# A change to a kernel

A Trainium2 kernel in Tile. Each change is traced through the code before it is run; then its result is given, and at the end why.

## The inputs

From the reference program:

~~~python
kernel_name = 'mk_adaln_ffn_d1_seqx_r4_c95fc1'
~~~

The reference program's inputs, by name, type and shape:

~~~text
x: float32 [32, 64, 1024]
itok_B_8_3872: int32 [32]
L0_cond_log_dt: float32 [64]
L0_cond_C: float32 [64, 64, 2]
L0_cond_log_A_real: float32 [64, 64]
L0_cond_A_imag: float32 [64, 64]
L0_cond_D: float32 [64]
L0_ffn_gate_qweight: int32 [128, 2752]
L0_ffn_gate_scales: float16 [8, 2752]
L0_ffn_gate_zeros: int32 [8, 344]
L0_ffn_up_qweight: int32 [128, 2752]
L0_ffn_up_scales: float16 [8, 2752]
L0_ffn_up_zeros: int32 [8, 344]
L0_ffn_down_qweight: int32 [344, 1024]
L0_ffn_down_scales: float16 [22, 1024]
L0_ffn_down_zeros: int32 [22, 128]
~~~

## The kernel

This version passes the check below. Parts that the changes do not touch are left out, as marked.

~~~python
from contextlib import ExitStack, nullcontext
import numpy as np
import concourse.bass as bass
import concourse.tile as tile
from concourse import mybir
from concourse._compat import with_exitstack
F32 = mybir.dt.float32
F16 = mybir.dt.float16
F8 = mybir.dt.float8e4
# ... lines 10 to 15 stand in the diff
PSUM = bass.MemoryType.PSUM
DRAM = bass.MemoryType.DRAM
B, H, L, N = 32, 64, 1024, 64
# ... lines 19 to 31 stand in the diff
LN2_LO = -2.12194440e-4
TWO_PI = 6.283185307179586
EXPM1 = (0.00139338, 0.00836325, 0.04166646, 0.16666577, 0.5, 1.0)
def split_bits(v, *bits):
    parts = []
    for b in bits:
        e = np.floor(np.log2(abs(v)))
        q = 2.0 ** (e - b + 1)
        p = np.floor(v / q) * q
        parts.append(float(p))
        v -= p
    return parts + [float(np.float32(v))]
C1, C2, C3 = split_bits(TWO_PI, 8, 8)
NCONST = 108
def shape_constants():
    c = np.zeros((128, NCONST), np.float32)
    c[:, 0:32] = np.arange(32)
    c[:, 32:64] = 32 * np.arange(32)
# ... lines 50 to 55 stand in the diff
def head_coefficients(nc, side, co, temp, prm, sgn, h0, nh):
    t = lambda n=1: temp([128, n, nh], F32) if n > 1 else temp([128, nh], F32)
    ts, tt, stt = nc.vector.tensor_scalar, nc.vector.tensor_tensor, nc.vector.scalar_tensor_tensor
    gt, gs = side.tensor_tensor, side.tensor_scalar
    hs = slice(h0, h0 + nh)
    wide = lambda a: a.unsqueeze(1).to_broadcast([128, 2, nh])
    def expm1_parts(x):
        n = x.shape[1] if len(x.shape) == 3 else 1
        k, r, q, p2 = t(n), t(n), t(n), t(n)
        ts(k, x, LOG2E, MAGIC, ALU.mult, ALU.add)
        ts(k, k, -MAGIC, None, ALU.add)
        stt(r, k, -LN2_HI, x, ALU.mult, ALU.add)
        stt(r, k, -LN2_LO, r, ALU.mult, ALU.add)
        ts(p2.bitcast(I32), k, 127.0, 8388608.0, ALU.add, ALU.mult)
        ts(q, r, EXPM1[0], None, ALU.mult)
        for c in EXPM1[1:]:
            stt(q, q, c, r, ALU.add, ALU.mult)
        return q, p2
    ex = t(2)
    ts(ex, prm[:, 0:2, hs], -87.0, 88.0, ALU.max, ALU.min)
    q, p2 = expm1_parts(ex)
    stt(ex, q, 1.0, p2, ALU.add, ALU.mult)
# ... lines 78 to 81 left out
    stt(na, ea, -1.0, dt, ALU.mult, ALU.mult)
    tt(w, aim, dt, ALU.mult)
    yield
    ts(wh, w, 1.0 / TWO_PI, MAGIC / 8192.0, ALU.mult, ALU.add)
    ts(wh, wh, -MAGIC / 8192.0, None, ALU.add)
    stt(wl, wh, -C1, w, ALU.mult, ALU.add)
# ... lines 88 to 104 left out
    nc.scalar.activation(sh, fr, AF.Sin, scale=3.1415925)
    nc.scalar.activation(sn, fr, AF.Sin, scale=6.283185)
# ... lines 107 to 135 left out
def decay_tables_wide(nc, pool, co, cst, h0, nh):
# ... lines 137 to 143 left out
    yield [xd[:, h:h + 8] for h in range(0, nh, 8)]
def phase_tables(nc, side, pool, co, cst, h0, nh):
    ts, tt, stt = nc.vector.tensor_scalar, nc.vector.tensor_tensor, nc.vector.scalar_tensor_tensor
    hs = slice(h0, h0 + nh)
    idx = cst[:, 0:64].unsqueeze(1).to_broadcast([128, nh, 64])
    per = lambda a, n: a[:, hs].unsqueeze(2).to_broadcast([128, nh, n])
    t = lambda name, n: pool.tile([128, nh, n], F32, name=name)
    off1, off2 = cst[:, 64:65], cst[:, 65:66]
    ph, pl = t("ph", 64), t("pl", 64)
    tt(ph, per(co["wh"], 64), idx, ALU.mult)
    side.tensor_tensor(pl, per(co["wl"], 64), idx, ALU.mult)
    r1, r2 = t("r1", 64), t("r2", 32)
    ts(r1, ph, off1, MAGIC, ALU.add, ALU.add)
    ts(r2, ph[:, :, 32:], off2, MAGIC, ALU.add, ALU.add)
    stt(r1, r1, MAGIC, ph, ALU.subtract, ALU.subtract)
    stt(r2, r2, MAGIC, ph[:, :, 32:], ALU.subtract, ALU.subtract)
    stt(r1, r1, off1, pl, ALU.subtract, ALU.subtract)
    stt(r2, r2, off2, pl[:, :, 32:], ALU.subtract, ALU.subtract)
    for r in (r1, r2):
        nc.scalar.activation(r, r, AF.Sin, scale=3.1415925)
    for r in (r1, r2):
        sq_op = nc.scalar.activation(r, r, AF.Square, scale=1.4142135623730951)
    return r1, r2, sq_op
def kernel_factors(nc, pool, co, xd, s1, s2, h0, nh):
    tt, stt = nc.vector.tensor_tensor, nc.vector.scalar_tensor_tensor
    per = lambda a: a[:, h0:h0 + nh].unsqueeze(2).to_broadcast([128, nh, 32])
    t = lambda name: pool.tile([128, 8, 32], F32, name=name, bufs=2)[:, :nh, :]
    e1, e2 = t("e1t"), t("e2t")
    stt(e2, s1[:, :, :32], 1.0, xd[:, :, :32], ALU.subtract, ALU.mult)
    stt(e1, s1[:, :, 32:], 1.0, per(co["ab"][:, 0]), ALU.subtract, ALU.mult)
    stt(s2, s2, 1.0, per(co["ab"][:, 1]), ALU.subtract, ALU.mult)
# ... lines 175 to 180 stand in the diff
    def tile(self, shape, dtype, name):
        return self.take(shape, dtype, name)
class Core:
    def __init__(self, ctx, tc, io):
        self.tc, self.nc, self.io = tc, tc.nc, io
        pool = lambda name, **k: ctx.enter_context(tc.tile_pool(name=name, **k))
        self.keep = pool("keep", bufs=1)
# ... lines 188 to 212 stand in the diff
            self.ps[place] = self.ps_stack[place].enter_context(self.tc.tile_pool(
                name=f"ps_{place}_{mode}", bufs=PLACES[place, mode], space=PSUM,
                side="left" if place == "a" else "right"))
            self.ps_mode[place] = mode
    def need(self, *keys):
        while not self.ready.issuperset(keys):
            next(self.unpacking)
    def psum(self, name, place="a"):
        shape = [128, 2 if self.ps_mode[place] == "pair" else 1, 512]
        return self.ps[place].tile(shape, F32, name=name, tag=place)
    def pool_first(self, out, a, b, op):
        with self.tc.high_priority(offset=300):
            self.nc.gpsimd.tensor_tensor(out, a, b, op)
    def dve(self, ns):
        self.lag = max(-LAG_LIMIT, min(LAG_LIMIT, self.lag + ns))
    def act(self, ns):
        self.lag = max(-LAG_LIMIT, min(LAG_LIMIT, self.lag - ns))
    def scratch(self, tiles):
        spaces = [[t.rearrange("p g t -> p (g t)") if len(t.shape) == 3 else t.rearrange("p g k t -> p (g k t)"), 0]
                  for t in tiles]
        def take(shape, dt, name=None):
            n = 1
            for d in shape[1:]:
                n *= d
            size = n * SIZE[dt] // 2
            for sp in spaces:
                if sp[1] + size <= sp[0].shape[1]:
                    v = sp[0][:shape[0], sp[1]:sp[1] + size].bitcast(dt)
                    sp[1] += size
                    if len(shape) == 3:
                        v = v.rearrange("p (a b) -> p a b", b=shape[2])
                    return v
            raise ValueError(name)
        return take
    def after(self, key):
        return self.tc.issue_after(self.marks[key]) if key in self.marks else nullcontext()
    def mark(self, key, inst):
        self.marks[key] = inst.ins
    def load_params(self, take):
        nc, io = self.nc, self.io
        self.prm = take([128, 5, H], F32)
        nc.sync.dma_start(self.prm, io["prm"])
        self.cst = self.keep.tile([128, NCONST], F32, name="cst")
        nc.sync.dma_start(self.cst, io["cst"])
    def load_small(self):
        nc, io, take = self.nc, self.io, self.take
        self.lens = take([128, B], I32)
        nc.sync.dma_start(self.lens, io["lens"])
        self.sgu = take([128, NT, GH], F16)
# ... lines 262 to 267 stand in the diff
        nc.vector.tensor_copy(lf, self.lens)
        self.mask = self.keep.tile([128, 8, B], F32, name="mask")
        nc.vector.tensor_tensor(
            self.mask,
            self.cst[:, 68:76].unsqueeze(2).to_broadcast([128, 8, B]),
            lf.unsqueeze(1).to_broadcast([128, 8, B]),
            ALU.is_lt,
        )
        nc.vector.tensor_scalar(self.mask, self.mask, 1.0 / KSCALE, None, ALU.mult)
    def scale_ratios(self, s16, nt, g, name, last_factor):
        nc, keep = self.nc, self.keep
        ratio = keep.tile([128, nt, g - 1], F32, name=name + "r")
        last = keep.tile([128, nt], F32, name=name + "l")
        s, z = self.take([128, nt, g], F32), self.take([128, nt, g], F32)
        nc.scalar.copy(s, s16)
        for t0, t1, p0, p1, f in last_factor:
            nc.scalar.mul(last[p0:p1, t0:t1], s[p0:p1, t0:t1, g - 1], f)
        nc.vector.tensor_scalar(z, s, 0.0, 2.0 ** -60, ALU.is_equal, ALU.mult)
        nc.vector.tensor_tensor(s, s, z, ALU.add)
        for t0 in range(0, nt, 11):
            t1 = min(nt, t0 + 11)
            nc.vector.reciprocal(z[:, t0:t1], s[:, t0:t1])
        nc.vector.tensor_tensor(ratio, s[:, :, : g - 1], z[:, :, 1:], ALU.mult)
# ... lines 291 to 297 stand in the diff
                             skip_group_check=True)
        kb = pool.tile([32, 2, 8, 32], F16, name="kb", bufs=2)[:, :, :nh, :]
        nc.scalar.activation(kb[:, 0], q, AF.Copy, scale=KSCALE)
        nc.vector.scalar_tensor_tensor(kb[:, 1], q, KSCALE, kb[:, 0], ALU.mult, ALU.subtract)
        for k in range(2):
            (nc.scalar if h0 < 8 else nc.sync).dma_start(
                self.kpad[h0:h0 + nh, k, 128:].rearrange("h (a b) -> a h b", b=32), kb[:, k])
        self.known.update(range(h0, h0 + nh))
    def taps(self, pool, h0):
        if h0 // 16 not in self.dm:
            dm = pool.tile([1, 16, 32], F32, name="dm") if h0 >= 32 else self.take([1, 16, 32], F32)
            self.nc.sync.dma_start(dm, self.io["dpad"][:, h0:h0 + 16, :])
            self.dm[h0 // 16] = dm
    def group(self, pool, h0, nh, xd, tables=None):
        nc, co = self.nc, self.co
        side = nc.vector
        self.taps(pool, h0)
        with self.after("dve" if h0 >= 32 else ("y", 15)):
            s1, s2, sq_op = phase_tables(nc, side, tables or pool, co, self.cst, h0, nh)
        self.mark(("sq", h0), sq_op)
        self.dve(3900)
        self.act(3000)
        yield
        with self.after("dve" if h0 >= 32 else None):
            e1, e2, last = kernel_factors(nc, pool, co, xd[:, h0 % 8:h0 % 8 + nh], s1, s2, h0, nh)
        self.mark(("e", h0), last)
        self.dve(2100)
        self.factors = e1, e2
        yield
        self.make_kernel(pool, e1, e2, h0, nh)
        yield
    def groups(self, pool, tables, starts):
        steps = decay_tables_wide(self.nc, tables, self.co, self.cst, starts[0], 8 * len(starts))
        next(steps)
        for _ in range(4):
            yield
        with self.after("act"):
            xds = next(steps)
        self.act(2000 * len(xds))
        yield
        for h0, xd in zip(starts, xds):
            yield from self.group(pool, h0, 8, xd)
    def conv_fetch(self, k):
        self.raw[k] = [self.take([128, 32 * B], d) for d in (F32, F16, F16)]
        self.us[k] = [r.rearrange("p (c h b) -> p c h b", h=4, b=B) for r in self.raw[k]]
        self.nc.sync.dma_start(self.raw[k][0], self.io["xF"][k])
    def conv_split(self, k, after):
        u, uh, ul = self.us[k]
        with self.after(("sq", after)):
            self.nc.scalar.copy(uh, u)
        with self.after(("e", after)):
            self.nc.vector.tensor_tensor(ul, u, uh, ALU.subtract)
        self.us[k] = uh, ul
    def conv_load(self, h0):
        nc = self.nc
        u = self.cv.tile([128, 8, 4, B], F32, name="u", bufs=1)
        nc.sync.dma_start(u.rearrange("p c h b -> p (c h b)"), self.io["xF"][h0 // 4])
        uh = self.cv.tile([128, 8, 4, B], F16, name="uh")
        ul = self.cv.tile([128, 8, 4, B], F16, name="ul")
        nc.scalar.copy(uh, u)
        self.act(1000)
        nc.vector.tensor_tensor(ul, u, uh, ALU.subtract)
        self.dve(1200)
        return uh, ul
    def toeplitz(self, h):
# ... lines 363 to 369 stand in the diff
            t0 = self.cv.tile([128, 2, L], F16, name="t0", bufs=3)
        self.nc.sync.dma_start(
            t0, bass.AP(self.kpad.tensor, self.kpad.offset + h * 2304 + 1, ap=[[1, 128], [1152, 2], [1, L]])
        )
        return t0
    def conv_head(self, hh):
        nc = self.nc
        h = hh % 16
        for k in range(hh, hh + 4):
            if k // 4 not in self.us and k // 16 == hh // 16:
                self.us[k // 4] = self.conv_load(4 * (k // 4))
        for k in range(hh, hh + (16 if hh < 16 else 3)):
            if k not in self.t0 and k // 16 == hh // 16 and k in self.known:
                self.t0[k] = self.toeplitz(k)
# ... lines 384 to 390 stand in the diff
                nc.tensor.matmul(
                    q[:, d:, h % 2, :], t0[:, lw, 128 * d:128 * d + 128], uu[:, 0:8 - d, h % 4, :],
                    start=(d == 0 and k == 0 and h % 2 == 0), stop=(d == 7 and k == 2 and h % 2 == 1),
                    skip_group_check=True,
                )
            yield
        if h % 2 == 1:
            ts = slice(32 * (h - 1), 32 * (h + 1))
            y = self.cv.tile([128, 8, 2, B], F32, name="y", bufs=2)
# ... lines 400 to 407 stand in the diff
            self.dve(660)
            self.act(570)
# ... lines 410 to 465 stand in the diff
            self.mark("dve", self.nc.vector.tensor_scalar(q, q, col, None, ALU.mult))
        else:
            self.act(220 + 370 * n)
            self.mark("act", self.nc.scalar.activation(q, q, AF.Copy, scale=col))
    def products(self, i, b, v):
        nc = self.nc
        if b == 0:
            hl = self.ihl[:, i]
        else:
            hl = self.fw.tile([128, 2, 512], F16, name="spill", bufs=1)
        nc.scalar.copy(hl[:, 0], v)
        self.act(520)
# ... lines 478 to 514 stand in the diff
            if g < GH - 1:
                self.rescale(q, self.rgu[:, ct, g:g + 1], 2)
                yield
        last = self.lgu[:, ct:ct + 1]
        if ct < 21:
            sg = self.fw.tile([128, 2, 512], F32, name="sg", tag="sg", bufs=2)
            nc.scalar.activation(sg, q, AF.Silu, scale=last)
            self.act(1000)
            self.sg[ct] = sg
        elif ct < 42:
            v = self.fw.tile([128, 2, 512], F32, name="v", bufs=1)
            nc.vector.scalar_tensor_tensor(v, q, last, self.sg.pop(ct - 21), ALU.mult, ALU.mult)
            self.dve(1200)
            for b in range(2):
                self.products(ct - 21, b, v[:, b])
        else:
            sg = self.fw.tile([128, 2, 512], F32, name="sg", tag="sg", bufs=2)
            v = self.fw.tile([128, 2, 512], F32, name="v", bufs=1)
            lo, hi = slice(0, 64), slice(64, 128)
            nc.scalar.activation(sg[hi], q[lo], AF.Silu, scale=last[lo])
            nc.vector.scalar_tensor_tensor(v[hi], q[hi], last[hi], sg[hi], ALU.mult, ALU.mult)
            for b, ic in enumerate(self.ic):
# ... lines 537 to 571 stand in the diff
        xr = pool([128, 2, 512], F32) if callable(pool) else pool.tile([128, 2, 512], F32, name="xr", tag="sg", bufs=2)
# ... lines 573 to 606 stand in the diff
                active.remove(a)
# ... lines 608 to 617 stand in the diff
                while credit[side] >= 1:
                    credit[side] -= 1
                    next(side, None)
@with_exitstack
def tile_ssm_ffn(ctx, tc, io):
    nc = tc.nc
    c = Core(ctx, tc, io)
    keep = c.keep
    def drain(gens):
        for u, ahead in zip(gens, gens[2:] + [None, None]):
            for n, _ in enumerate(u):
# ... lines 629 to 636 stand in the diff
    kg = kg_stack.enter_context(tc.tile_pool(name="kg", bufs=1))
    take = c.scratch(c.x[1])
    c.load_params(take)
    zero = take([H, 2, 128], F16)
    nc.gpsimd.memset(zero, 0.0)
    warm = take([128, 1], F32)
    nc.vector.memset(warm, 0.0)
    nc.scalar.activation(warm, warm, AF.Exp)
    co = c.co = {k: keep.tile([128, H], F32, name=k) for k in ("wh", "wl", "na")}
    co["ab"] = keep.tile([128, 2, H], F32, name="ab")
# ... lines 647 to 652 stand in the diff
    nc.sync.dma_start(c.kpad[:, :, 0:128], zero)
    next(unpacks[0])
    next(unpacks[1])
    for k in range(2, 4):
        c.conv_fetch(k)
    c.taps(kg, 16)
    xd = [decay_tables(nc, kg, co, c.cst, h0) for h0 in (0, 8)]
    next(steps)
    next(steps)
    tables = ScratchPool(take)
# ... lines 663 to 669 stand in the diff
            pass
        for h in range(h0, h0 + 4):
            c.t0[h] = c.toeplitz(h)
        busy(8 - 4 * k)
        c.conv_split(k, h0)
    next(g8)
    next(g8)
    c.masks()
    with c.after(("sq", 8)):
        xd += [decay_tables(nc, kg, co, c.cst, h0) for h0 in (16, 24)]
    tc.no_sync_barrier()
    g16, g24 = (c.group(kg, h0, 8, xd[h0 // 8]) for h0 in (16, 24))
    def ratios_gu():
        c.rgu, c.lgu = c.scale_ratios(c.sgu, NT, GH, "gu", [
            (0, 21, 0, 128, 1.0), (21, 42, 0, 128, 0.0625), (42, 43, 0, 64, 1.0), (42, 43, 64, 128, 0.0625)])
    def ratios_dn():
        c.rdn, c.ldn = c.scale_ratios(c.sdn, GH, GI, "dn", [(0, 8, 0, 128, 16.0)])
    def kernel_8():
        next(g8)
        for k in (2, 3):
            c.conv_split(k, 8)
# ... lines 691 to 698 stand in the diff
    next(g24)
    def second():
        next(g24)
        c.us[4] = c.conv_load(16)
        for _ in range(6):
            yield
        next(g16)
        for h in range(16, 19):
            c.t0[h] = c.toeplitz(h)
        for _ in range(14):
            yield
# ... lines 710 to 716 stand in the diff
    def slowly(gen):
        for _ in gen:
# ... lines 719 to 725 stand in the diff
            c.prm = take([128, 5, H], F32)
            nc.sync.dma_start(c.prm, io["prm"])
            yield from slowly(head_coefficients(nc, nc.vector, co, take, c.prm, c.cst[:, 66:67], 32, 32))
            yield from slowly(c.groups(kg2, ScratchPool(take), (32, 40, 48, 56)))
        for blk in (2, 3):
            yield from c.conv(blk)
    def residuals():
        take = c.scratch(c.x[0])
        c.res = [c.residual(take, n0, 3) for n0 in (0, 2, 4, 6)]
        yield
    late_it = late()
    sides = {
        0: [(unpack_it, RATES["first"][0], False), (second(), RATES["first"][1], True)],
        1: [(unpack_it, RATES["second"], False)],
        2: [(unpack_it, RATES["pairs"], False)],
        3: [(late_it, RATES["late"], False)],
# ... lines 742 to 758 stand in the diff
    A = np.asarray
    xt = A(x).transpose(2, 1, 0)
    C = A(L0_cond_C)
    log_dt = np.broadcast_to(A(L0_cond_log_dt)[None, :], (N, H))
    prm = np.stack([A(L0_cond_log_A_real).T, log_dt, A(L0_cond_A_imag).T, C[:, :, 0].T, C[:, :, 1].T], 1)
    dpad = np.zeros((1, H, 32), np.float32)
# ... lines 765 to 771 stand in the diff
        "prm": np.concatenate([prm, prm], 0),
        "cst": shape_constants(),
        "dpad": dpad,
# ... lines 775 to 784 stand in the diff
    import concourse.bacc as bacc
    from concourse.bass_utils import run_bass_kernel_spmd
    arrays = layout(**inputs)
    nc = bacc.Bacc("TRN2", target_bir_lowering=False, num_devices=1)
    io = {k: nc.dram_tensor(k, v.shape, mybir.dt.from_np(v.dtype), kind="ExternalInput").ap()
          for k, v in arrays.items()}
    io["out"] = nc.dram_tensor("out", (L, H * B), F32, kind="ExternalOutput").ap()
    with tile.TileContext(nc) as tc:
        tile_ssm_ffn(tc, io)
    r = run_bass_kernel_spmd(nc, [arrays], core_ids=[0])
    out = r.results[0]["out"].reshape(L, H, B)
    return np.ascontiguousarray(out.transpose(2, 1, 0))
~~~

## The check

Each version is built for the chip and then run in the instruction-level simulator with its race detector on. The run must end, and the outputs must be finite and agree with the reference within bounds. A version can fail by a data race, a semaphore race, a deadlock, NaN or inf, wrong values, a read of memory that it has not written, or a refusal by the build. The simulator fills memory that was never written with NaN and refuses most reads of bytes that still belong to an earlier tile. Tile gives a tile its slot at its first write; tiles of one tag take their slots in the order in which the code first writes them, while other ready work may be reordered; a deadlock over slots is found when the kernel is built.

## Change 1, to the kernel above

~~~diff
--- before.py
+++ after.py
@@ -10,6 +10,7 @@
 I32 = mybir.dt.int32
 I8 = mybir.dt.int8
 U8 = mybir.dt.uint8
+U16 = mybir.dt.uint16
 AF = mybir.ActivationFunctionType
 ALU = mybir.AluOpType
 SIZE = {F32: 4, I32: 4, F16: 2}
@@ -19,13 +20,12 @@
 INTER = 2752
 GH, GI = 8, 22
 NT = 43
-GU_CHUNKS = [(0, 512), (512, 512), (1024, 512), (1536, 512), (2048, 512), (2560, 192)]
+NI = 21
+PIECE, DPIECE, ZBYTES = 2048, 2816, 66560
 KSCALE = 64.0
-PLACES = {("a", "pair"): 1, ("a", "single"): 2, ("b", "pair"): 3, ("b", "single"): 6}
+PLACES = {("a", "pair"): 1, ("a", "single"): 2, ("b", "pair"): 3}
 MAGIC = 12582912.0
-LOW_NIBBLES = 0x0F0F0F0F
-UNPACK_SPLIT_NS, UNPACK_NIBBLE_NS = 900, 600
-RATES = {"first": (0.06, 2.6), "second": 0.14, "pairs": 0.25, "late": 1.35}
+RATES = {"first": (0.1, 5.2), "second": 0.5, "pairs": 0.45, "late": 2.4}
 LAG_LIMIT = 6000.0
 LOG2E = 1.4426950408889634
 LN2_HI = 0.693359375
@@ -50,6 +50,7 @@
     c[:64, 64], c[64:, 64] = 0.0, -0.25
     c[:64, 65], c[64:, 65] = -0.25, 0.0
     c[:64, 66], c[64:, 66] = 2.0, -2.0
+    c[:, 67] = np.array([0, 4] * 64, np.int32).view(np.float32)
     c[:, 76] = 1.0
     c[:, 68:76] = np.arange(128)[:, None] + 128 * np.arange(8)[None, :]
     return c
@@ -175,6 +176,15 @@
     tt(e1, e1, s2, ALU.add)
     last = tt(e1, e1, xd[:, :, 32:], ALU.mult)
     return e1, e2, last
+class Later:
+    def __init__(self, make, *args):
+        self.make, self.args, self.gen = make, args, None
+    def __iter__(self):
+        return self
+    def __next__(self):
+        if self.gen is None:
+            self.gen = self.make(*self.args)
+        return next(self.gen)
 class ScratchPool:
     def __init__(self, take):
         self.take = take
@@ -188,25 +198,26 @@
         self.cv = pool("cv", bufs=2)
         self.fw = pool("fw", bufs=2)
         self.up_stack = ctx.enter_context(ExitStack())
-        self.up = self.up_stack.enter_context(tc.tile_pool(name="up", bufs=2, side="right"))
+        self.up = self.up_stack.enter_context(tc.tile_pool(name="up", bufs=3, side="right"))
         self.dram = pool("dram", bufs=1, space=DRAM)
         self.ps, self.ps_stack, self.ps_mode = {}, {}, {}
         for place in "ba":
             self.ps_stack[place] = ctx.enter_context(ExitStack())
-            self.banks(place, "single")
+            self.banks(place, "single" if place == "a" else "pair")
         self.lag = 0.0
         self.kpad = self.dram.tile([H, 2, 1152], F16, name="kpad")
         self.dm, self.known, self.ready = {}, set(), set()
         self.marks = {}
         self.sg, self.t0, self.us, self.raw = {}, {}, {}, {}
+        self.passed, self.loaded = {}, {}
         keep = self.keep
-        self.wgu = [[keep.tile([128, GH, min(w, 2688 - w0)], F8, name=f"w{which}{w0}") for w0, w in GU_CHUNKS]
-                    for which in range(2)]
+        self.w = keep.tile([128, NI, 2, GH, 128], F8, name="w")
         self.wmix = keep.tile([128, GH, 128], F8, name="wmix")
         self.x = [[keep.tile([128, 8, 512], F16, name=f"x{k}{b}") for k in "hl"] for b in range(2)]
         self.ihl = keep.tile([128, 21, 2, 512], F16, name="ihl")
         self.ic = [keep.tile([128, 512], F16, name=f"ic{b}") for b in range(2)]
         self.spill = self.dram.tile([21, 128, 2, 512], F16, name="spill")
+        self.zc = self.dram.tile([128, ZBYTES // 128], U8, name="zc")
     def banks(self, place, mode):
         if self.ps_mode.get(place) != mode:
             self.ps_stack[place].close()
@@ -262,6 +273,18 @@
         nc.sync.dma_start(self.sgu, io["sgu"])
         self.sdn = take([128, GH, GI], F16)
         nc.sync.dma_start(self.sdn, io["sdn"])
+    def zero_points(self, take):
+        nc = self.nc
+        ts, stt = nc.vector.tensor_scalar, nc.vector.scalar_tensor_tensor
+        raw = take([128, ZBYTES // 512], I32)
+        nc.sync.dma_start(raw, self.io["zeros"])
+        t = take([128, ZBYTES // 512], I32)
+        lanes, out = raw.bitcast(U16), t.bitcast(U16)
+        ts(out, lanes, 4, 0x0F00, ALU.logical_shift_right, ALU.bitwise_and)
+        ts(lanes, lanes, 0x000F, None, ALU.bitwise_and)
+        nc.vector.tensor_tensor(out, out, lanes, ALU.bitwise_or)
+        ts(out, out, 0x3F3F, None, ALU.bitwise_xor)
+        nc.sync.dma_start(self.zc, t.bitcast(U8))
     def masks(self):
         nc = self.nc
         lf = self.take([128, B], F32)
@@ -291,7 +314,7 @@
         return ratio, last
     def make_kernel(self, pool, e1, e2, h0, nh):
         nc = self.nc
-        q = self.psum("kq")[:32, 0, :32 * nh].rearrange("p (h n) -> p h n", n=32)
+        q = self.psum("kq", "b" if h0 < 16 else "a")[:32, 0, :32 * nh].rearrange("p (h n) -> p h n", n=32)
         nc.tensor.matmul(q, self.cst[0:1, 76:108], self.dm[h0 // 16][:, h0 % 16:h0 % 16 + nh], start=True, stop=False, skip_group_check=True)
         for h in range(nh):
             nc.tensor.matmul(q[:, h, :], e1[:, h, :], e2[:, h, :], start=False, stop=(h == nh - 1),
@@ -363,7 +386,7 @@
         halves = lambda t: t.rearrange("p (k l) -> p k l", k=2)
         if h < 8 or h == 15:
             j = h % 15
-            t0 = halves(self.wgu[j % 2][1 + j // 2].rearrange("p g w -> p (g w)").bitcast(F16))
+            t0 = halves(self.w[:, 5 + 2 * j:7 + 2 * j].rearrange("p i k g w -> p (i k g w)").bitcast(F16))
         elif 11 <= h < 15:
             t0 = halves(self.raw[h - 11][0].bitcast(F16))
         else:
@@ -384,7 +407,7 @@
         uh, ul = self.us[hh // 4]
         t0 = self.t0[hh]
         if h % 2 == 0:
-            self.cq = self.psum("cq", "b" if hh < 16 else "a")[:, 0].rearrange("p (c h b) -> p c h b", h=2, b=B)
+            self.cq = self.psum("cq")[:, 0].rearrange("p (c h b) -> p c h b", h=2, b=B)
         q = self.cq
         for d in range(8):
             for k, (lw, uu) in enumerate(((0, uh), (0, ul), (1, uh))):
@@ -400,8 +423,9 @@
             yv = y.rearrange("p g h b -> p g (h b)")
             xh, xl = self.x[hh // 16 % 2]
             with self.tc.high_priority(offset=100), nullcontext():
-                self.mark(("y", hh), nc.vector.tensor_tensor(
-                    y, q, self.mask.unsqueeze(2).to_broadcast([128, 8, 2, B]), ALU.mult))
+                masked = nc.vector.tensor_tensor(y, q, self.mask.unsqueeze(2).to_broadcast([128, 8, 2, B]), ALU.mult)
+                self.mark(("y", hh), masked)
+                self.mark("dve", masked)
                 nc.scalar.copy(xh[:, :, ts], yv)
                 split = nc.vector if h == 15 else nc.gpsimd
                 split.tensor_tensor(xl[:, :, ts], yv, xh[:, :, ts], ALU.subtract)
@@ -410,56 +434,37 @@
     def conv(self, blk):
         for h in range(16):
             yield from self.conv_head(16 * blk + h)
-    def unpack(self, src, zsrc, dst, rows, w):
-        nc, up = self.nc, self.up
-        ts = nc.vector.tensor_scalar
-        p = up.tile([128, 512], I32, name="upk_p")[:rows, :w]
-        nc.sync.dma_start(p, src)
-        z = up.tile([128, 2, 64], I32, name="upk_z")[:rows, :, :w // 8]
-        nc.sync.dma_start(z[:, 0], zsrc)
-        yield
-        a = up.tile([128, 2, 512], I32, name="upk_a", bufs=1)[:rows, :, :w]
-        m = up.tile([128, 8, 512], F8, name="upk_m")[:rows, :, :w]
+    def unpack(self, dst, src, z0, key):
+        nc = self.nc
+        n = dst.shape[1]
+        raw = dst.bitcast(U8)
+        nc.sync.dma_start(raw, bass.AP(src.tensor, src.offset, ap=[[src.ap[0][0], 64], [0, 2], [1, n]]))
+        z = self.up.tile([128, DPIECE], U8, name="z")[:, :n]
+        nc.sync.dma_start(z, bass.AP(self.zc.tensor, self.zc.offset + z0, ap=[[0, 128], [1, n]]))
+        yield
         with self.after("dve"):
-            ts(z[:, 1], z[:, 0], 4, None, ALU.logical_shift_right)
-            ts(z, z, LOW_NIBBLES, -1, ALU.bitwise_and, ALU.bitwise_xor)
-            ts(a[:, 0], p, LOW_NIBBLES, None, ALU.bitwise_and)
-            ts(a[:, 1], p, 4, LOW_NIBBLES, ALU.logical_shift_right, ALU.bitwise_and)
-        self.dve(UNPACK_SPLIT_NS * w / 512)
-        yield
-        minus = z.bitcast(I8)
-        for j in range(8):
-            q = a[:, j % 2].bitcast(U8).rearrange("p (c e b) -> p e c b", e=2, b=4)[:, :, :, j // 2]
-            out = m[:, j, :].rearrange("p (c e) -> p e c", e=2)
+            nc.vector.tensor_scalar(dst.bitcast(U16), dst.bitcast(U16), self.cst[:, 67:68].bitcast(I32), 0x0F0F,
+                                    ALU.logical_shift_right, ALU.bitwise_and)
+        self.dve(150 + n / 8)
+        cuts = list(range(0, n, 1024)) + [n]
+        for a, b in zip(cuts, cuts[1:]):
+            lanes = dst[:, a:b].bitcast(I32)
+            nc.gpsimd.tensor_tensor(lanes, lanes, z[:, a:b].bitcast(I32), ALU.add)
+        yield
+        for a, b in zip(cuts, cuts[1:]):
             with self.after("dve"):
-                nc.vector.tensor_tensor(out, q, minus, ALU.add, saturate=False)
-            self.dve(UNPACK_NIBBLE_NS * w / 512)
-            if j % 2 == 1 and j < 7:
-                yield
-        nc.sync.dma_start(dst.rearrange("(r j) w -> r j w", j=8), m)
-    def unpack_gu(self, which, w0, w):
-        md = self.dram.tile([L, w], F8, name=f"m{which}{w0}")
-        yield from self.unpack(
-            self.io["qgu"][which, :, w0:w0 + w], self.io["zgu"][which, :, w0 // 8:(w0 + w) // 8], md, 128, w)
-        load = lambda d, a, b: self.nc.sync.dma_start(d, md[:, a:b].rearrange("(g p) w -> p g w", p=128))
-        full = min(w, 2688 - w0)
-        load(self.wgu[which][w0 // 512], 0, full)
-        self.ready.add((which, w0 // 512))
-        if full < w:
-            load(self.wmix[:, :, 64 * which:64 * which + 64], full, w)
-    def unpack_dn(self, i, w0, w):
-        rows = (128, 128, 88)[i]
-        md = self.dram.tile([rows * 8, w], F8, name=f"md{i}_{w0}")
-        yield from self.unpack(
-            self.io["qdn"][128 * i:128 * i + rows, w0:w0 + w],
-            self.io["zdn"][128 * i:128 * i + rows, w0 // 8:(w0 + w) // 8], md, rows, w)
-        ng = rows * 8 // 128
-        wd = self.wd[i][w0 // 512]
-        self.ready.add(("dn", i, w0 // 512))
-        self.nc.sync.dma_start(wd[:, 0:ng], md[:ng * 128, :].rearrange("(g p) w -> p g w", p=128))
-        if i == 2:
-            for half in range(2):
-                self.nc.sync.dma_start(wd[64 * half:64 * half + 64, 5], md[640:704, :])
+                nc.vector.tensor_scalar(dst[:, a:b], raw[:, a:b], -64.0, None, ALU.add, saturate=False)
+            self.dve(150 + (b - a) / 2)
+            if b == n:
+                self.ready.add(key)
+            yield
+    def unpack_gu(self, i):
+        if i < NI:
+            return self.unpack(self.w[:, i].rearrange("p k g w -> p (k g w)"), self.io["qgu"][i], PIECE * i, ("gu", i))
+        return self.unpack(self.wmix.rearrange("p g w -> p (g w)"), self.io["qmix"], PIECE * NI, ("gu", NI))
+    def unpack_dn(self, k, half):
+        return self.unpack(self.wd[k][:, 11 * half:11 * half + 11].rearrange("p g w -> p (g w)"), self.io["qdn"][k, half],
+                           PIECE * NI + 1024 + DPIECE * (2 * k + half), ("dn", k, half))
     def rescale(self, q, col, n=1):
         if self.lag <= 0:
             self.dve(130 + 535 * n)
@@ -478,37 +483,41 @@
         self.pool_first(hl[:, 1], v, hl[:, 0], ALU.subtract)
         if b == 1:
             nc.sync.dma_start(self.spill[i], hl)
-    def gu_one(self, ct, b, place):
-        nc = self.nc
-        q = self.psum("chq", place)[:, 0]
-        cols = slice(128 * (ct % 21), 128 * (ct % 21) + 128)
+    def rescale_two(self, q, cols):
+        if self.lag <= 0:
+            self.dve(1200)
+            self.mark("dve", self.nc.vector.tensor_tensor(q, q, cols.to_broadcast([128, 2, 512]), ALU.mult))
+        else:
+            self.act(1180)
+            for k in range(2):
+                self.mark("act", self.nc.scalar.activation(q[:, k], q[:, k], AF.Copy, scale=cols[:, k]))
+    def gu_one(self, i, b, place):
+        nc = self.nc
+        self.need(("gu", i))
+        q = self.psum("chq", place)
         xh, xl = self.x[b]
         for g in range(GH):
-            lw = self.wgu[ct // 21][0][:, g, cols]
-            nc.tensor.matmul(q, lw, xh[:, g, :], start=(g == 0), stop=False, skip_group_check=True)
-            nc.tensor.matmul(q, lw, xl[:, g, :], start=False, stop=(g == GH - 1), skip_group_check=True)
+            for k in range(2):
+                lw = self.w[:, i, k, g, :]
+                nc.tensor.matmul(q[:, k], lw, xh[:, g, :], start=(g == 0), stop=False, skip_group_check=True)
+                nc.tensor.matmul(q[:, k], lw, xl[:, g, :], start=False, stop=(g == GH - 1), skip_group_check=True)
             if g < GH - 1:
-                self.rescale(q, self.rgu[:, ct, g:g + 1])
+                self.rescale_two(q, self.rgu[:, i:i + NI + 1:NI, g:g + 1])
                 yield
-        last = self.lgu[:, ct:ct + 1]
-        if ct < 21:
-            sg = self.fw.tile([128, 2, 512], F32, name="sg", tag="sg", bufs=2)[:, 0]
-            nc.scalar.activation(sg, q, AF.Silu, scale=last)
-            self.act(580)
-            self.sg[ct] = sg
-        else:
-            v = self.fw.tile([128, 2, 512], F32, name="v", bufs=1)[:, 0]
-            nc.vector.scalar_tensor_tensor(v, q, last, self.sg.pop(ct - 21), ALU.mult, ALU.mult)
-            self.dve(660)
-            self.products(ct - 21, b, v)
+        sg = self.fw.tile([128, 2, 512], F32, name="sg", tag="sg", bufs=2)[:, 0]
+        nc.scalar.activation(sg, q[:, 0], AF.Silu, scale=self.lgu[:, i:i + 1])
+        self.act(580)
+        v = self.fw.tile([128, 2, 512], F32, name="v", bufs=1)[:, 0]
+        nc.vector.scalar_tensor_tensor(v, q[:, 1], self.lgu[:, NI + i:NI + i + 1], sg, ALU.mult, ALU.mult)
+        self.dve(660)
+        self.products(i, b, v)
         yield
     def gu_pair(self, ct, place):
         nc = self.nc
-        self.need(*((k, ct % 21 // 4 if ct < 42 else 5) for k in ((ct // 21,) if ct < 42 else (0, 1))))
+        self.need(("gu", ct % 21 if ct < 42 else 21))
         q = self.psum("chq", place)
-        cols = slice(128 * (ct % 21 % 4), 128 * (ct % 21 % 4) + 128)
         for g in range(GH):
-            lw = self.wmix[:, g] if ct == 42 else self.wgu[ct // 21][ct % 21 // 4][:, g, cols]
+            lw = self.wmix[:, g] if ct == 42 else self.w[:, ct % NI, ct // NI, g, :]
             for b, (xh, xl) in enumerate(self.x):
                 nc.tensor.matmul(q[:, b], lw, xh[:, g, :], start=(g == 0), stop=False, skip_group_check=True)
                 nc.tensor.matmul(q[:, b], lw, xl[:, g, :], start=False, stop=(g == GH - 1), skip_group_check=True)
@@ -537,35 +546,35 @@
                 nc.scalar.copy(ic[hi], v[hi, b])
                 nc.vector.tensor_tensor(ic[lo], v[hi, b], ic[hi], ALU.subtract)
         yield
-    def dn_chain(self, nt, blk, place):
-        nc = self.nc
-        self.need(*(("dn", i, nt // 4) for i in range(3)))
-        q = self.psum("chq", place)[:, 0]
+    def dn_pair(self, k, blk, place):
+        nc = self.nc
+        self.need(*(("dn", k, half) for half in range(2)))
+        q = self.psum("chq", place)
         for g in range(GI):
-            lw = self.wd[g // 8][nt // 4][:, g % 8, 128 * (nt % 4):128 * (nt % 4) + 128]
+            while blk % 2 == 1 and g < 21 and not self.loaded.get((blk, g)):
+                yield
+            for j in range(2):
+                lw = self.wd[k][:, g, 128 * j:128 * j + 128]
+                if g < 21:
+                    nc.tensor.matmul(q[:, j], lw, self.ihl[:, g, 0], start=(g == 0), stop=False, skip_group_check=True)
+                    nc.tensor.matmul(q[:, j], lw, self.ihl[:, g, 1], start=False, stop=False, skip_group_check=True)
+                else:
+                    nc.tensor.matmul(q[:, j], lw, self.ic[blk % 2], start=False, stop=True, skip_group_check=True)
             if g < 21:
-                nc.tensor.matmul(q, lw, self.ihl[:, g, 0], start=(g == 0), stop=False, skip_group_check=True)
-                nc.tensor.matmul(q, lw, self.ihl[:, g, 1], start=False, stop=False, skip_group_check=True)
-                self.rescale(q, self.rdn[:, nt, g:g + 1])
-                if nt == 7 and blk % 2 == 0:
+                self.rescale_two(q, self.rdn[:, 2 * k:2 * k + 2, g:g + 1])
+                self.passed[blk, g] = self.passed.get((blk, g), 0) + 1
+                if blk % 2 == 0 and self.passed[blk, g] == 4:
                     nc.sync.dma_start(self.ihl[:, g], self.spill[g])
+                    self.loaded[blk + 1, g] = True
                 yield
-            else:
-                nc.tensor.matmul(q, lw, self.ic[blk % 2], start=False, stop=True, skip_group_check=True)
-        rows, cols = slice(128 * nt, 128 * nt + 128), slice(512 * blk, 512 * blk + 512)
-        if blk == 3:
-            xr = self.res[nt // 2]
-        elif nt % 2 == 0:
-            xr = self.xr = self.residual(self.fw, nt, blk)
-        else:
-            xr = self.xr
-        xr = xr[:, nt % 2]
-        o = self.fw.tile([128, 512], F16, name="o", bufs=3)
-        self.act(580)
-        for part in ((slice(0, 256), slice(256, 512)) if (blk, nt) == (3, 7) else (slice(0, 512),)):
-            nc.scalar.activation(o[:, part], q[:, part], AF.Copy, scale=self.ldn[:, nt:nt + 1])
-            (nc.gpsimd if blk < 3 else nc.vector).tensor_tensor(xr[:, part], xr[:, part], o[:, part], ALU.add)
-        nc.sync.dma_start(self.io["out"][rows, cols], xr)
+        xr = self.res[k] if blk == 3 else self.residual(self.fw, 2 * k, blk)
+        o = self.fw.tile([128, 2, 512], F16, name="o", bufs=2)
+        self.act(1180)
+        for j in range(2):
+            n = 2 * k + j
+            nc.scalar.activation(o[:, j], q[:, j], AF.Copy, scale=self.ldn[:, n:n + 1])
+            (nc.gpsimd if blk < 3 else nc.vector).tensor_tensor(xr[:, j], xr[:, j], o[:, j], ALU.add)
+            nc.sync.dma_start(self.io["out"][128 * n:128 * n + 128, 512 * blk:512 * blk + 512], xr[:, j])
         yield
     def residual(self, pool, n0, blk):
         rows, cols = slice(128 * n0, 128 * n0 + 256), slice(512 * blk, 512 * blk + 512)
@@ -573,34 +582,39 @@
         self.nc.sync.dma_start(
             xr, self.io["xT"].rearrange("l h b -> l (h b)")[rows, cols].rearrange("(k p) t -> p k t", p=128))
         return xr
-def roll(c, items, sides, spare):
+def roll(c, items, sides, wide):
     items, active = list(items), []
     used = {"a": 0, "b": 0}
     stage, credit = 0, {}
-    def place(s, kind):
-        for where in "ba":
-            room = PLACES[where, kind] if kind == "pair" or where == "b" else spare[s]
-            if used[where] == 0 and room:
-                c.banks(where, kind)
-            if c.ps_mode[where] == kind and used[where] < room:
-                return where
+    def place(s):
+        if used["b"] < PLACES["b", "pair"]:
+            return "b"
+        if s in wide and used["a"] == 0:
+            return "a"
+        return None
     def begin():
         nonlocal stage
-        where = place(*items[0][:2]) if items else None
+        where = place(items[0][0]) if items else None
         if where is None:
             return None
-        s, kind, make = items.pop(0)
+        s, make = items.pop(0)
         if s != stage:
             for side, _, must in sides.get(stage, ()):
                 for _ in side if must else ():
                     pass
             stage = s
+        if where == "a":
+            c.banks("a", "pair")
         used[where] += 1
-        active.append((s, make(where), where))
+        active.append([s, make(where), where, 0])
         return active[-1]
     while items or active:
         begin()
         for a in list(active):
+            if not items and len(active) > 2 and a[3] > 1 + min(o[3] for o in active) and a[3] == max(o[3] for o in active):
+                a[3] -= 0.25
+                continue
+            a[3] += 1
             try:
                 next(a[1])
             except StopIteration:
@@ -608,10 +622,11 @@
                 used[a[2]] -= 1
                 new = begin()
                 if new:
+                    new[3] += 1
                     next(new[1])
             if any(o[0] < stage for o in active):
                 continue
-            if stage in sides and c.ps_mode["a"] == "pair" and used["a"] == 0 and stage in (3, 4):
+            if stage not in wide and used["a"] == 0:
                 c.banks("a", "single")
             for side, rate, _ in sides.get(stage, ()):
                 credit[side] = credit.get(side, 0.0) + rate
@@ -629,8 +644,7 @@
                 if n == 1 and ahead is not None:
                     next(ahead)
                 yield
-    unpacks = ([c.unpack_gu(which, w0, w) for w0, w in GU_CHUNKS for which in range(2)]
-               + [c.unpack_dn(i, w0, 512) for w0 in (0, 512) for i in range(3)])
+    unpacks = [c.unpack_gu(i) for i in range(NI + 1)] + [Later(c.unpack_dn, k, half) for k in range(4) for half in range(2)]
     unpack_it = c.unpacking = drain(unpacks)
     c.take = c.scratch([c.ihl])
     kg_stack = ExitStack()
@@ -647,6 +661,7 @@
     steps = head_coefficients(nc, nc.vector, co, take, c.prm, c.cst[:, 66:67], 0, 32)
     next(steps)
     c.taps(kg, 0)
+    c.zero_points(take)
     c.load_small()
     for k in range(2):
         c.conv_fetch(k)
@@ -663,7 +678,7 @@
     def busy(n):
         e1, e2 = (e.rearrange("p h n -> p (h n)") for e in c.factors)
         for _ in range(n):
-            nc.tensor.matmul(c.psum("wq")[:, 0, :128], e1, e2, start=True, stop=True)
+            nc.tensor.matmul(c.psum("wq", "b")[:, 0, :128], e1, e2, start=True, stop=True)
     g8 = c.group(kg, 8, 8, xd[1])
     for k, h0 in enumerate((0, 4)):
         for _ in c.group(kg, h0, 4, xd[0], tables):
@@ -691,8 +706,9 @@
     events = {7: kernel_8, 56: ratios_gu, 72: ratios_dn}
     for i, _ in enumerate(c.conv(0)):
         if i in events:
-            events[i]()
-        if i % 8 == 0 and 16 <= i <= 96:
+            with c.after("dve"):
+                events[i]()
+        if i % 4 == 0 and 32 <= i <= 104:
             next(unpack_it)
     next(g16)
     next(g16)
@@ -710,7 +726,7 @@
         next(g24)
         kg_stack.close()
         wdp = ctx.enter_context(tc.tile_pool(name="wdp", bufs=1))
-        c.wd = [[wdp.tile([128, (8, 8, 6)[i], 512], F8, name=f"wd{i}{half}") for half in range(2)] for i in range(3)]
+        c.wd = [wdp.tile([128, GI, 256], F8, name=f"wd{k}") for k in range(4)]
         for _ in range(10):
             yield
         yield from c.conv(1)
@@ -719,7 +735,7 @@
             for _ in range(7):
                 yield
     def late():
-        c.need(*(("dn", i, k) for i in range(3) for k in range(2)))
+        c.need(*(("dn", k, half) for k in range(4) for half in range(2)))
         c.up_stack.close()
         with tc.tile_pool(name="kg2", bufs=1, side="right") as kg2:
             take = c.scratch(c.x[0])
@@ -742,17 +758,16 @@
         4: [(late_it, RATES["late"], True)],
         6: [(residuals(), 1.0, True)],
     }
-    spare = {0: 0, 1: 2, 3: 1, 4: 0, 6: 2, 7: 2}
     def one(s, b):
-        return [(s, "single", lambda where, ct=ct: c.gu_one(ct, b, where)) for i in range(4) for ct in (i, 21 + i)]
+        return [(s, lambda where, i=i: c.gu_one(i, b, where)) for i in range(4)]
     def pairs(s, i0):
         order = [ct for i in range(i0, 21) for ct in (i, 21 + i)] + [42]
-        return [(s, "pair", lambda where, ct=ct: c.gu_pair(ct, where)) for ct in order]
+        return [(s, lambda where, ct=ct: c.gu_pair(ct, where)) for ct in order]
     def down(s, blk):
-        return [(s, "single", lambda where, nt=nt: c.dn_chain(nt, blk, where)) for nt in range(8)]
+        return [(s, lambda where, k=k: c.dn_pair(k, blk, where)) for k in range(4)]
     items = one(0, 0) + one(1, 1) + pairs(2, 4) + down(3, 0) + down(4, 1) + pairs(5, 0) + down(6, 2) + down(7, 3)
     c.lag = 0.0
-    roll(c, items, sides, spare)
+    roll(c, items, sides, (1, 2, 5, 6, 7))
 def layout(x, itok_B_8_3872, L0_cond_log_dt, L0_cond_C, L0_cond_log_A_real, L0_cond_A_imag, L0_cond_D,
            L0_ffn_gate_qweight, L0_ffn_gate_scales, L0_ffn_gate_zeros, L0_ffn_up_qweight, L0_ffn_up_scales,
            L0_ffn_up_zeros, L0_ffn_down_qweight, L0_ffn_down_scales, L0_ffn_down_zeros):
@@ -765,7 +780,18 @@
     dpad[0, :, 0] = A(L0_cond_D)
     gs, us, ds = A(L0_ffn_gate_scales), A(L0_ffn_up_scales), A(L0_ffn_down_scales)
     cols = np.concatenate([gs[:, :2688], us[:, :2688], gs[:, 2688:], us[:, 2688:]], 1)
-    zgu = np.stack([A(L0_ffn_gate_zeros), A(L0_ffn_up_zeros)], 0)
+    def byte_rows(q):
+        return np.ascontiguousarray(q).view(np.uint8).reshape(*q.shape, 4).transpose(0, 2, 1).reshape(-1, q.shape[1])
+    def zero_bytes(z):
+        return np.ascontiguousarray(z).view(np.uint8)
+    qgu = np.stack([byte_rows(A(q)) for q in (L0_ffn_gate_qweight, L0_ffn_up_qweight)], 0).reshape(2, GH, 64, INTER)
+    qdn = byte_rows(A(L0_ffn_down_qweight))
+    qdn = np.concatenate([qdn, qdn[-32:]], 0).reshape(2, 11, 64, 4, 256)
+    zgu = np.stack([zero_bytes(A(z)) for z in (L0_ffn_gate_zeros, L0_ffn_up_zeros)], 0)
+    zdn = zero_bytes(A(L0_ffn_down_zeros)).reshape(2, 11, 4, 128)
+    zeros = np.concatenate([
+        zgu[:, :, :1344].reshape(2, GH, NI, 64).transpose(2, 0, 1, 3).ravel(),
+        zgu[:, :, 1344:].transpose(1, 0, 2).ravel(), zdn.transpose(2, 0, 1, 3).ravel()])
     io = {
         "xT": xt,
         "xF": xt.reshape(8, 128, 16, 4 * B)[:, ::-1].transpose(2, 1, 0, 3).reshape(16, 128, 32 * B),
@@ -775,10 +801,10 @@
         "lens": np.broadcast_to(A(itok_B_8_3872)[None, :], (128, B)),
         "sgu": cols.reshape(GH, NT, 128).transpose(2, 1, 0),
         "sdn": ds.reshape(GI, 8, 128).transpose(2, 1, 0),
-        "zgu": np.repeat(zgu, 16, 1),
-        "zdn": np.repeat(A(L0_ffn_down_zeros), 16, 0),
-        "qgu": np.stack([A(L0_ffn_gate_qweight), A(L0_ffn_up_qweight)], 0),
-        "qdn": A(L0_ffn_down_qweight),
+        "zeros": np.ascontiguousarray(np.repeat(zeros, 2).reshape(128, ZBYTES // 128)).view(np.int32),
+        "qgu": qgu[..., :2688].reshape(2, GH, 64, NI, 128).transpose(3, 2, 0, 1, 4).reshape(NI, 64, PIECE),
+        "qmix": qgu[..., 2688:].transpose(2, 1, 0, 3).reshape(64, PIECE // 2),
+        "qdn": qdn.transpose(3, 0, 2, 1, 4).reshape(4, 2, 64, DPIECE),
     }
     return {k: np.ascontiguousarray(v) for k, v in io.items()}
 def kernel(**inputs):
~~~

### Trace

1. Hunks in order.
- U16, NI=21, PIECE, DPIECE and ZBYTES are added; PLACES drops ("b","single"); RATES change.
- `cst` column 67 gets integers 0 and 4.
- `Later` defers a generator.
- `up` has bufs=3; place "b" starts as "pair"; `wgu` becomes one tile `w` [128,21,2,8,128] F8; DRAM tile `zc` is new.
- `zero_points` builds `zc`. `make_kernel` takes its bank from "b" when h0<16.
- `toeplitz` scratch moves to `self.w[:, 5+2j:7+2j]`. `cq` goes to "a"; mark "dve" is added.
- `unpack` writes its packed bytes straight into `dst`. `gu_one`, `dn_pair` and `roll` are reworked as pairs.
- Main: the unpack list, `busy` on "b", the unpack cadence in `conv(0)`, `wd`, `late`, items, `layout`.

2. Zero points. `np.repeat(zeros, 2)` makes each 16-bit lane b,b. `(lane >> 4) & 0x0F00` puts the high nibble in byte 1, `lane & 0x000F` puts the low nibble in byte 0, and the XOR with 0x3F3F gives 63-z. The weight is then q + 63 - z - 64 = q-z-1, as the old XOR with -1 gave. The largest byte sum is 78, so no carry leaves a byte. The Trainium skill (GPSIMD page) says an add with all operands one 32-bit integer dtype is exact and wrapping. The arithmetic closes.

3. Sizes. 21*2048 + 1024 + 8*2816 = 43008 + 1024 + 22528 = 66560 = ZBYTES. `raw` is [128,130] I32 = 520 bytes per partition, and `zc` is [128,520]. Closed.

4. Weight layout. Byte row m holds K = 2m (low nibble) and 2m+1 (high nibble). The source AP `[[s,64],[0,2],[1,n]]` gives partitions 2r and 2r+1 the same row, and column 67 shifts by 0 or 4. `qgu` transposed (3,2,0,1,4) is (21,64,2,8,128), matching `w[:, i]`. `qmix` is (64,8,2,64), matching `wmix`. Down: 1376+32 = 1408 = 2*11*64 rows, whose last 32 are the duplicate that the old half-loop loaded. Closed. The 64x2 source against a 128-partition destination has equal counts; the Trainium skill does not say how the builder compares them.

5. First reads of `zc`: `c.zero_points(take)` precedes `next(unpacks[0])`, and both name the `zc` tensor. Closed. The scratch total inside `c.x[1]` cannot be formed, since lines of `head_coefficients` are left out.

6. `w` as Toeplitz scratch. For h = 0..7, j = h, so the slices are w[5:7], w[7:9], ..., w[19:21]. Each is 2*2048 = 4096 bytes, viewed as 2x1024 F16. For h = 15, `j = h % 15` = 0, so w[5:7] again. Half 0 is exactly w[5] and half 1 exactly w[6]. Question: is any of w[5] or w[6] claimed by an unpack before head 15 has read them?

7. When t0[15] is written. `conv_head` yields once per d, so 8 per head and 128 for the block; head h covers i = 8h .. 8h+7. `kernel_8` runs at i = 7 and its `next(g8)` reaches `make_kernel(h0=8, nh=8)`, whose `known.update` adds 8..15. Head 1 then loads every known k up to hh+15, including 15: `self.t0[k] = self.toeplitz(k)`. So t0[15] is put in w[5:7] at about i = 8, after head 0's reads. The guard `k not in self.t0` means it is never reloaded. Head 15's matmuls read it from about i = 120.

8. When w[5] is claimed. The unpack cadence is `if i % 4 == 0 and 32 <= i <= 104: next(unpack_it)`, which is 19 calls. A gate/up unpack yields after its DMA, after the Pool adds, and after each of its two cuts (0..1024, 1024..2048), 4 in all. The first yield of pieces 0 and 1 is consumed up front; later pieces' first yield is consumed by `if n == 1 and ahead is not None: next(ahead)`. So `drain` takes 3 calls per piece.
- Piece 0: calls 1-3; at call 2 piece 2's DMA is traced.
- Piece 1: calls 4-6; at call 5, piece 3's.
- Piece 2: calls 7-9; at call 8, piece 4's.
- Piece 3: calls 10-12; at call 11, piece 5's, that is at i = 32+40 = 72.
- Piece 4: calls 13-15; at call 14, piece 6's, i = 84.
- Piece 5: calls 16-18, i = 92..100. Piece 6's first processing step is call 19, i = 104.

9. What that writes. A piece's first step is now `nc.sync.dma_start(raw, ...)` with `raw = dst.bitcast(U8)`, dst = `self.w[:, 5]`. At i = 72, in head 9, this replaces half 0 of t0[15]; at i = 84 piece 6 replaces half 1. In the old code the first step wrote an `up` tile, and `wgu` was touched only by the `load` at the very end, so starting ahead did no harm. Could Tile put the new DMA after head 15's matmuls? It orders accesses by the order in which they were traced: the matmuls at i = 120 come after the piece-5 writes and become readers of those writes. The overwrite is properly ordered, so it is no race; it is also the same tile, so no stale-tile read and no unwritten bytes.

10. What head 15 sees. By call 18 w[5] holds fp8 encodings of q-z-1, from -16 to 15. Byte pairs read as F16 have high bytes up to about 0x57 or 0xD8, hence finite numbers in the tens to low hundreds. w[6] after call 19 holds bytes 48..78, also finite as F16. Neither is head 15's kernel. The matmuls `t0[:, lw, 128*d:...]` for both lw use them, for all 8 d, so every batch column of head 15 is wrong. The values enter `x[0]`, pass through the gate/up and down products, and reach `out`. An overflow in a later F16 copy is conceivable but not indicated by these magnitudes.

11. Other heads. Heads 1..7 use w[7:21]; w[7] is claimed at call 17, i = 96, long after head 1 ended at i = 15. Heads 8..10 are in `cv` and 11..14 in `raw`. Only head 15 is hit.

12. PSUM places. "b" as pair has 3 slots of 2 banks and "a" single 2 slots of 1 bank: 8 banks. `cq` through "a" alternates with `kq` there once h0>=16. `roll` switches "a" to "pair" only when used["a"] is 0. `second` and `late` run in stages 0, 3 and 4, which are not in `wide`, so "a" is single there. Closed.

13. `dn_pair` spill loading. For even blk, `passed == 4` means all four pairs have traced their reads of ihl[:, g] before the load, and odd blk waits on `loaded`. Pairs of the even block can be at most four, and three or four places serve them in item order, so the earlier ones finish and the fourth gets its place. Closed.

14. Weighing. Step 9 is fixed by the program order of generator calls and so holds on every schedule: head 15's Toeplitz matrix is replaced by unpacked weights before use. Nothing found refuses the build or leaves an access unordered. The forecast is a run that ends with finite but wrong outputs for one head, with inf a lesser possibility.

Verdict before the run: it gives wrong values (chance of passing: 7 in 100).

### Result

The version produced NaN or inf.

~~~text
NonfiniteError: o_4192 has 18 nonfinite elements, 0.0274658203125%
~~~

## Trying a fix

Steps 6 to 9 found it. The message's 18 nonfinite elements are 0.0274658203125% of 65536, one 128 by 512 half of F16 tile `o`: likely overflow from head 15's replaced matrix. Head 15 needs a slice no unpack reaches, loaded after its previous reader; `w[19:21]` after head 7 serves.

~~~diff
--- before.py
+++ after.py
@@ -386,5 +386,5 @@
         halves = lambda t: t.rearrange("p (k l) -> p k l", k=2)
         if h < 8 or h == 15:
-            j = h % 15
+            j = h % 8
             t0 = halves(self.w[:, 5 + 2 * j:7 + 2 * j].rearrange("p i k g w -> p (i k g w)").bitcast(F16))
         elif 11 <= h < 15:
@@ -402,5 +402,5 @@
             if k // 4 not in self.us and k // 16 == hh // 16:
                 self.us[k // 4] = self.conv_load(4 * (k // 4))
-        for k in range(hh, hh + (16 if hh < 16 else 3)):
+        for k in range(hh, hh + (8 if hh < 16 else 3)):
             if k not in self.t0 and k // 16 == hh // 16 and k in self.known:
                 self.t0[k] = self.toeplitz(k)
~~~

Heads 0 to 7 keep their slices. Head 15 gets j = 7, and the lookahead of 8 first reaches it in head 8, after head 7's reads are traced. The 19 unpack calls start nothing beyond piece 7, so `w[19:21]` stays intact. No space is added, and the three `cv` slots still take heads 8 to 10 in order. The remaining risk is a later fault that the nonfinite stop hid, in the down blocks for example. Chance of passing: 85 in 100.

The patched version passed the check.

The run confirms that head 15's slice was the fault; F16 overflow stays an inference, and the patched version was not run on a chip. The patch cures it but shortens the lookahead of block 0 from 16 heads to 8, so the Toeplitz loads of heads 9 to 15 come later in program order. Delaying `k == 15` alone might keep the longer lookahead for the other heads (untested). "a slice no unpack reaches" holds only within `conv(0)`: pieces 19 and 20 fill `w[19:21]` later.

## Why change 1 failed

The rule, from the code: borrowed scratch must outlive its last reader in program order, because Tile keeps that order and cannot know which data the reader wanted. Before the change the `load` of `wgu[0][1]`, head 15's scratch, fell to the thirteenth `unpack_it` call, and the block made eleven. A chip would be harmed too (not run), since the wrong bytes follow from program order.

The trace in hindsight. Step 10 chose the wrong symptom, and step 14 carried it into the forecast. It held that an overflow in a later F16 copy "is conceivable but not indicated by these magnitudes", having sized only the bytes. It did not follow them through the 1024-tap sums, the gate times up product, which grows with the square of the activations, and the F16 tile `o`. Entries of magnitude up to about 155 (0xD8D8) and an output format ending at 65504 made inf a serious candidate.

Step 10 also gave the weight range as -16 to 15. By step 2's q-z-1 with nibbles 0 to 15 it is -16 to 14, so the largest positive high byte is 0x56, not 0x57. High bytes of weights from -1 to 1 give F16 magnitudes below one, so its "tens to low hundreds" holds only for the larger weights. The call counts in step 8 recount correctly.

To carry over. When a change moves a write into a tile that is lent out as scratch, count the generator calls up to that write against the scratch's last read in program order. When garbage is finite, carry its size through products to the F16 outputs before choosing wrong values over inf.
